# A change to a kernel

A Trainium2 kernel in raw Bass. Each change is traced through the code before it is run; then its result is given, and at the end why.

## The reference

~~~python
import numpy as np
import jax
import jax.numpy as jnp
def _softmax(x, axis=-1):
    return jax.nn.softmax(x, axis=axis)
def _gelu(x):
    return jax.nn.gelu(x, approximate=True)
def _silu(x):
    return jax.nn.silu(x)
def _sigmoid(x):
    return jax.nn.sigmoid(x)
def _layernorm(x, axis=-1, eps=1e-05):
    m = jnp.mean(x, axis=axis, keepdims=True)
    v = jnp.var(x, axis=axis, keepdims=True)
    return (x - m) / jnp.sqrt(v + eps)
def _scatter_add(tgt, idx, src, axis=0):
    return tgt.at[idx].add(src)
def _segment_sum(src, seg, n):
    return jax.ops.segment_sum(src, seg, n)
kernel_name = 'mk_cond_seq_d1_seqx_r2_1c7d14'
def setup_inputs(seed: int=0):
    np.random.seed(seed)
    _w = jnp.asarray
    def _rec_inputs():
        import jax
        import jax.numpy as jnp
        _rk = jax.random.key(seed)
        x = -0.0003929 + 0.9999 * jax.random.normal(jax.random.fold_in(_rk, 1), (4, 1024, 512), jnp.float32)
        _lenS = 1024 - jax.random.randint(jax.random.fold_in(_rk, 7), (4,), 0, max(1, 1024 // 4) + 1, jnp.int32)
        _lenS2 = 1024 - jax.random.randint(jax.random.fold_in(_rk, 8), (4,), 0, max(1, 1024 // 4) + 1, jnp.int32)
        cond_1024 = 0.00782532 + 1.00527 * jax.random.normal(jax.random.fold_in(_rk, 11), (4, 512), jnp.float32)
        return (x, cond_1024)
    x, cond_1024 = _rec_inputs()
    def _L0_cond_setup():
        import jax, jax.numpy as jnp
        import numpy as np
        B, L, D, P = (8, 1024, 512, 128)
        def _ln(x):
            m = x.mean(-1, keepdims=True)
            v = x.var(-1, keepdims=True)
            return (x - m) * jax.lax.rsqrt(v + 1e-05)
        def _s5(u, Lam_re, Lam_im, B_re, B_im, C_re, C_im, D_diag, log_step):
            Lam = Lam_re + 1j * Lam_im
            dt = jnp.exp(log_step)
            Lam_bar = jnp.exp(Lam * dt)
            Bc = B_re + 1j * B_im
            B_bar = ((Lam_bar - 1.0) / Lam)[:, None] * Bc
            Bu = jnp.einsum('bld,pd->blp', u.astype(B_bar.dtype), B_bar)
            A = jnp.broadcast_to(Lam_bar, Bu.shape)
            def binop(e1, e2):
                a1, b1 = e1
                a2, b2 = e2
                return (a1 * a2, a2 * b1 + b2)
            _, xs = jax.lax.associative_scan(binop, (A, Bu), axis=1)
            Cc = C_re + 1j * C_im
            return 2.0 * jnp.einsum('blp,dp->bld', xs, Cc).real + D_diag * u
        key = jax.random.key(seed)
        ks = jax.random.split(key, 16)
        inp = {'y': jax.random.normal(ks[0], (B, L, D), jnp.float32), 't': jax.random.normal(ks[1], (B, D), jnp.float32), 'Wm': jax.random.normal(ks[2], (D, 6 * D), jnp.float32) * 0.02, 'bm': jax.random.normal(ks[3], (6 * D,), jnp.float32) * 0.02, 'Lam_re': -0.5 * jnp.ones((P,), jnp.float32), 'Lam_im': jnp.pi * jnp.arange(P, dtype=jnp.float32), 'B_re': jax.random.normal(ks[4], (P, D), jnp.float32) / np.sqrt(D), 'B_im': jax.random.normal(ks[5], (P, D), jnp.float32) / np.sqrt(D), 'C_re': jax.random.normal(ks[6], (D, P), jnp.float32) / np.sqrt(P), 'C_im': jax.random.normal(ks[7], (D, P), jnp.float32) / np.sqrt(P), 'D_diag': jax.random.normal(ks[8], (D,), jnp.float32), 'log_step': jax.random.uniform(ks[9], (P,), jnp.float32, np.log(0.001), np.log(0.1)), 'Wc': jax.random.normal(ks[10], (D, 2 * D), jnp.float32) * 0.02, 'bc': jax.random.normal(ks[11], (2 * D,), jnp.float32) * 0.02, 'W1': jax.random.normal(ks[12], (D, 4 * D), jnp.float32) / np.sqrt(D), 'b1': jnp.zeros((4 * D,), jnp.float32), 'W2': jax.random.normal(ks[13], (4 * D, D), jnp.float32) / np.sqrt(4 * D) * 0.1, 'b2': jnp.zeros((D,), jnp.float32)}
        return inp
    _L0_cond_all = _L0_cond_setup()
    _L0_cond_in = {k: v for k, v in _L0_cond_all.items() if k in ('Wm', 'bm', 'Lam_re', 'Lam_im', 'B_re', 'B_im', 'C_re', 'C_im', 'D_diag', 'log_step', 'Wc', 'bc', 'W1', 'b1', 'W2', 'b2')}
    del _L0_cond_all
    return {'x': x, 'cond_1024': cond_1024, 'L0_cond_Wm': _L0_cond_in['Wm'], 'L0_cond_bm': _L0_cond_in['bm'], 'L0_cond_Lam_re': _L0_cond_in['Lam_re'], 'L0_cond_Lam_im': _L0_cond_in['Lam_im'], 'L0_cond_B_re': _L0_cond_in['B_re'], 'L0_cond_B_im': _L0_cond_in['B_im'], 'L0_cond_C_re': _L0_cond_in['C_re'], 'L0_cond_C_im': _L0_cond_in['C_im'], 'L0_cond_D_diag': _L0_cond_in['D_diag'], 'L0_cond_log_step': _L0_cond_in['log_step'], 'L0_cond_Wc': _L0_cond_in['Wc'], 'L0_cond_bc': _L0_cond_in['bc'], 'L0_cond_W1': _L0_cond_in['W1'], 'L0_cond_b1': _L0_cond_in['b1'], 'L0_cond_W2': _L0_cond_in['W2'], 'L0_cond_b2': _L0_cond_in['b2']}
def reference(x, cond_1024, L0_cond_Wm, L0_cond_bm, L0_cond_Lam_re, L0_cond_Lam_im, L0_cond_B_re, L0_cond_B_im, L0_cond_C_re, L0_cond_C_im, L0_cond_D_diag, L0_cond_log_step, L0_cond_Wc, L0_cond_bc, L0_cond_W1, L0_cond_b1, L0_cond_W2, L0_cond_b2):
    import jax
    import jax.numpy as jnp
    def _L0_cond_ref(y, t, Wm, bm, Lam_re, Lam_im, B_re, B_im, C_re, C_im, D_diag, log_step, Wc, bc, W1, b1, W2, b2):
        import jax, jax.numpy as jnp
        import numpy as np
        B, L, D, P = (8, 1024, 512, 128)
        def _ln(x):
            m = x.mean(-1, keepdims=True)
            v = x.var(-1, keepdims=True)
            return (x - m) * jax.lax.rsqrt(v + 1e-05)
        def _s5(u, Lam_re, Lam_im, B_re, B_im, C_re, C_im, D_diag, log_step):
            Lam = Lam_re + 1j * Lam_im
            dt = jnp.exp(log_step)
            Lam_bar = jnp.exp(Lam * dt)
            Bc = B_re + 1j * B_im
            B_bar = ((Lam_bar - 1.0) / Lam)[:, None] * Bc
            Bu = jnp.einsum('bld,pd->blp', u.astype(B_bar.dtype), B_bar)
            A = jnp.broadcast_to(Lam_bar, Bu.shape)
            def binop(e1, e2):
                a1, b1 = e1
                a2, b2 = e2
                return (a1 * a2, a2 * b1 + b2)
            _, xs = jax.lax.associative_scan(binop, (A, Bu), axis=1)
            Cc = C_re + 1j * C_im
            return 2.0 * jnp.einsum('blp,dp->bld', xs, Cc).real + D_diag * u
        mod = t @ Wm + bm
        shift_a, scale_a, gate_a, shift_ff, scale_ff, gate_ff = jnp.split(mod, 6, axis=-1)
        y_mod = _ln(y) * (1 + scale_a[:, None]) + shift_a[:, None]
        a_y = _s5(y_mod, Lam_re, Lam_im, B_re, B_im, C_re, C_im, D_diag, log_step)
        y = y + gate_a[:, None] * a_y
        cond = t @ Wc + bc
        scale_c, shift_c = jnp.split(cond, 2, axis=-1)
        y_norm = _ln(y) * (1 + scale_c[:, None]) + shift_c[:, None]
        y_mod = y_norm * (1 + scale_ff[:, None]) + shift_ff[:, None]
        h = jax.nn.gelu(y_mod @ W1 + b1)
        ff_y = h @ W2 + b2
        return y + gate_ff[:, None] * ff_y
    x = _L0_cond_ref(x, cond_1024, L0_cond_Wm, L0_cond_bm, L0_cond_Lam_re, L0_cond_Lam_im, L0_cond_B_re, L0_cond_B_im, L0_cond_C_re, L0_cond_C_im, L0_cond_D_diag, L0_cond_log_step, L0_cond_Wc, L0_cond_bc, L0_cond_W1, L0_cond_b1, L0_cond_W2, L0_cond_b2)
    return x
_drawn_inputs = setup_inputs
def setup_inputs(seed=0):
    import zlib
    import numpy as np
    out = dict(_drawn_inputs(seed))
    spreads = {'L0_cond_Lam_re': (-0.5, 0.6), 'L0_cond_b1': (0.0, 2.0), 'L0_cond_b2': (0.0, 0.1)}
    factors = {'L0_cond_Wc': 3.112, 'L0_cond_bc': 64.0}
    for name, (base, spread) in spreads.items():
        noise = np.random.default_rng([zlib.crc32(name.encode()), seed]).standard_normal(out[name].shape)
        drawn = base * np.exp(spread * noise) if base else spread * noise
        out[name] = jnp.asarray(drawn.astype(out[name].dtype))
    for name, factor in factors.items():
        out[name] = (out[name] * factor).astype(out[name].dtype)
    return out
~~~

## The kernel

This version passes the check below. Parts that the changes do not touch are left out, as marked.

~~~python
from contextlib import ExitStack
import numpy as np
import concourse.bass as bass
from concourse import mybir
F32 = mybir.dt.float32
F32R = mybir.dt.float32r
I32 = mybir.dt.int32
ALU = mybir.AluOpType
ACT = mybir.ActivationFunctionType
P = 128
BATCH, LEN, D = 4, 1024, 512
STATES = 128
TOK = 512
PER_SEQ = LEN // TOK
BLOCKS = BATCH * PER_SEQ
KD = D // P
HID = 4 * D
FT = HID // P
GROUP = 4
GROUPS = FT // GROUP
LAG = 2
EPS = 1e-5
MODS = 8
FIRST_MODS = 3
A1, S1, GA, GD, A2, S2, GB, G2 = (KD * i for i in range(8))
PARAMS = 8 * KD
SM_BIAS, SM_B1, SM_B2, SM_D, SM_RE, SM_IM, SM_STEP = 0, MODS * KD, MODS * KD + FT, MODS * KD + FT + KD, \
    MODS * KD + FT + 2 * KD, MODS * KD + FT + 2 * KD + 1, MODS * KD + FT + 2 * KD + 2
SMALLS = SM_STEP + 1
COARSE, FINE = TOK // 32, 32
ANGLES = COARSE + FINE
ROUND = 1.5 * 2.0 ** 23
# ... lines 33 to 37 left out
        part = float(np.ldexp(np.round(np.ldexp(m, b)), int(e) - b))
# ... lines 39 to 41 left out
LN2_PARTS = f32_parts(np.log(2.0), [12])
TWO_PI_PARTS = f32_parts(2 * np.pi, [10, 10])
EXP_TERMS = [1.0 / float(np.prod(np.arange(1, k + 1))) for k in range(9)]
SIN_TERMS = [(-1.0) ** k / float(np.prod(np.arange(1, 2 * k + 2))) for k in range(7)]
COS_TERMS = [(-1.0) ** k / float(np.prod(np.arange(1, 2 * k + 1))) for k in range(8)]
RSQRT_GUESS = 0x5F3759DF
def build(nc, x_in, cond_in, small_in, mod_in, b_in, c_in, w1_in, w2_in, out):
    with ExitStack() as ctx:
        def sb(name, shape, dt=F32):
            return ctx.enter_context(nc.sbuf_tensor(name, shape, dt))
        def raw(name, shape):
            with nc.sbuf_tensor(name, shape, F32) as t:
                return t
        def sem(name):
            return ctx.enter_context(nc.semaphore(name))
        w1_raw = raw("w1_raw", [P, GROUPS, KD, TOK])
        w1_lo = sb("w1_lo", [P, GROUPS, KD, TOK], F32R)
        w1_hi = sb("w1_hi", [P, GROUPS, KD, TOK], F32R)
        mod_w = raw("mod_w", [P, MODS, KD, D])
# ... lines 61 to 63 left out
        b_raw = raw("b_raw", [P, KD, 2, STATES])
        b_lo = sb("b_lo", [P, KD, 2, STATES], F32R)
        b_hi = sb("b_hi", [P, KD, 2, STATES], F32R)
        c_raw = raw("c_raw", [P, 2, D])
        c_lo = sb("c_lo", [P, 2, D], F32R)
        c_hi = sb("c_hi", [P, 2, D], F32R)
        y = sb("y", [P, 2, KD, TOK])
        t = sb("t", [P, KD, TOK])
        u2_hi = sb("u2_hi", [P, KD, TOK], F32R)
        u2_lo = sb("u2_lo", [P, KD, TOK], F32R)
        s_hi = sb("s_hi", [P, 2, TOK], F32R)
        s_lo = sb("s_lo", [P, 2, TOK], F32R)
        h_hi = sb("h_hi", [P, 2, TOK], F32R)
        h_lo = sb("h_lo", [P, 2, TOK], F32R)
        q = sb("q", [P, 2, TOK])
        r = sb("r", [P, TOK])
        small = sb("small", [P, SMALLS])
        cond = sb("cond", [P, KD, BATCH])
# ... lines 82 to 86 left out
        out_c, out_s = sb("out_c", [P, TOK]), sb("out_s", [P, TOK])
        in_c, in_s = sb("in_c", [P, TOK]), sb("in_s", [P, TOK])
        state = sb("state", [P, 2])
        col = sb("col", [P, 24])
        coli = sb("coli", [P, 1], I32)
        ramp_i = sb("ramp_i", [P, ANGLES], I32)
        ang = sb("ang", [P, 6, ANGLES])
        acc = [ctx.enter_context(nc.psum_tensor(f"acc{m}", [P, TOK], F32)) for m in range(KD)]
        hid = [ctx.enter_context(nc.psum_tensor(f"hid{m}", [P, TOK], F32)) for m in range(2)]
        aux = [ctx.enter_context(nc.psum_tensor(f"aux{m}", [P, TOK], F32)) for m in range(2)]
        mod_ps = acc[0]
        small_in_sem, cond_in_sem = sem("small_loaded"), sem("cond_loaded")
        mod_loaded = [sem(f"mod_loaded{c}") for c in range(MODS)]
        b_loaded, c_loaded = sem("b_loaded"), sem("c_loaded")
        w1_loaded = [sem(f"w1_loaded{g}") for g in range(GROUPS)]
        w2_loaded = [sem(f"w2_loaded{g}") for g in range(GROUPS)]
        x_loaded = [[sem(f"x_loaded{s}_{k}") for k in range(KD)] for s in range(2)]
        y_stored = [sem(f"y_stored{k}") for k in range(KD)]
        mean_w_set = sem("mean_w_set")
        mods_done = sem("mods_done")
        b_hi_done, c_hi_done, w1_hi_done, w2_hi_done = (sem(f"{n}_hi_done") for n in ("b", "c", "w1", "w2"))
        b_split, c_split, w1_split, w2_split = (sem(f"{n}_split") for n in ("b", "c", "w1", "w2"))
        table_step = sem("table_step")
        tables_pool = sem("tables_pool")
        table_dve = sem("table_dve")
        params_step = sem("params_step")
        half_sum = sem("half_sum")
# ... lines 114 to 139 left out
        NEWTON_FIRST, NEWTON = 1 + 3, 1 + 3 * 3
        ROT = 14
# ... lines 142 to 146 left out
            block(BLOCKS - 1, 1)
        is_last = lambda n: isinstance(n, int) and n == BLOCKS - 1
        is_first = lambda n: isinstance(n, int) and n == 0
        block = ctx.enter_context(nc.Block())
        @block.sync
        def _(sp):
            sp.dma_start(small[:], small_in).then_inc(small_in_sem, 16)
            sp.dma_start(cond[:], cond_in).then_inc(cond_in_sem, 16)
            def load_x(n, s):
                for k in range(KD):
                    if not (isinstance(n, int) and n < 2):
                        sp.wait_ge(y_stored[k], n * 16 - 16)
                    sp.dma_start(y[:, s, k, :], x_in[n, :, k, :]).then_inc(x_loaded[s][k], 16)
            def load_mod(c):
                sp.dma_start(mod_w[:, c], mod_in[c]).then_inc(mod_loaded[c], 16)
            load_x(0, 0)
            for c in range(FIRST_MODS):
                load_mod(c)
            sp.dma_start(b_raw[:], b_in).then_inc(b_loaded, 16)
            sp.dma_start(c_raw[:], c_in).then_inc(c_loaded, 16)
            for g in range(GROUPS):
                sp.dma_start(w1_raw[:, g], w1_in[g]).then_inc(w1_loaded[g], 16)
            for c in range(FIRST_MODS, MODS):
                load_mod(c)
            load_x(1, 1)
            for g in range(GROUPS):
                sp.wait_ge(mods_done, g + 1)
                sp.dma_start(w2_raw[:, g * GROUP:(g + 1) * GROUP], w2_in[:, g * GROUP:(g + 1) * GROUP])\
                    .then_inc(w2_loaded[g], 16)
            def io(n, s):
                for k in range(KD):
                    sp.wait_ge(y_out, n * KD + k + 1)
                    sp.dma_start(out[n, :, k, :], y[:, s, k, :]).then_inc(y_stored[k], 16)
            io(0, 0)
            load_x(2, 0)
# ... lines 182 to 192 left out
        def _(pool):
            nc.gpsimd.memset(mean_w[:], 1.0 / D).then_inc(mean_w_set, 1)
            steps = [0]
            def then(ins):
                steps[0] += 1
                ins.then_inc(table_step, 1)
                pool.wait_ge(table_step, steps[0])
            def ts(o, a, s1, s2, op0=ALU.mult, op1=ALU.add):
                then(nc.gpsimd.tensor_scalar(o, a, s1, s2, op0, op1))
            def tt(o, a, b, op):
                then(nc.gpsimd.tensor_tensor(o, a, b, op))
# ... lines 204 to 207 left out
            j = ang[:, 0]
            then(nc.gpsimd.tensor_copy(j, ramp_i[:]))
            pool.wait_ge(small_in_sem, 16)
            def exp(o, a, k, f, p):
                ts(p, a, -87.0, 88.0, ALU.max, ALU.min)
                ts(k, p, float(np.float32(1 / np.log(2.0))), ROUND)
                ts(k, k, ROUND, None, ALU.subtract, ALU.bypass)
                for part in LN2_PARTS:
                    ts(f, k, -part, None, ALU.mult, ALU.bypass)
                    tt(p, p, f, ALU.add)
                ts(f, p, EXP_TERMS[8], EXP_TERMS[7])
                for term in EXP_TERMS[6::-1]:
                    ts(f, f, p, term)
                ts(k, k, 127.0, 2.0 ** 23, ALU.add, ALU.mult)
                then(nc.gpsimd.tensor_copy(coli[:], k))
                tt(o, f, coli[:].bitcast(F32), ALU.mult)
            dt_c, r_c, th = c(0), c(1), c(2)
            exp(dt_c, step, c(3), c(4), c(5))
            tt(c(6), re, dt_c, ALU.mult)
            exp(r_c, c(6), c(3), c(4), c(5))
            tt(th, im, dt_c, ALU.mult)
            ts(c(3), th, float(np.float32(1 / (2 * np.pi))), ROUND)
            ts(c(3), c(3), ROUND, None, ALU.subtract, ALU.bypass)
# ... lines 231 to 244 left out
            ts(half, turns, float(np.float32(np.pi)), None, ALU.mult, ALU.bypass)
            w, sn, cs = ang[:, 2], ang[:, 3], ang[:, 4]
            tt(w, half, half, ALU.mult)
            for o, terms in ((sn, SIN_TERMS), (cs, COS_TERMS)):
                ts(o, w, terms[-1], terms[-2])
                for term in terms[-3::-1]:
                    tt(o, o, w, ALU.mult)
                    ts(o, o, term, None, ALU.add, ALU.bypass)
            tt(sn, sn, half, ALU.mult)
            tt(cs, cs, sn, ALU.mult)
            tt(sn, sn, sn, ALU.mult)
            ts(ang[:, 1], cs, 2.0, None, ALU.mult, ALU.bypass)
            ts(ang[:, 2], sn, -2.0, 1.0)
            tt(c(7), re, re, ALU.mult)
            tt(c(8), im, im, ALU.mult)
            tt(c(7), c(7), c(8), ALU.add)
            nc.gpsimd.memset(c(9), 0.0).then_inc(tables_pool, 1)
            for g in range(GROUPS):
                part = slice(g * GROUP, (g + 1) * GROUP)
                pool.wait_ge(w2_hi_done, g + 1)
                nc.gpsimd.tensor_tensor(w2_lo[:, part], w2_raw[:, part], w2_hi[:, part].bitcast(F32),
                                        ALU.subtract).then_inc(w2_split, 1)
        @block.tensor
        def _(pe):
            def product(dst, w_hi, w_lo, v_hi, v_lo, first, last):
                nc.tensor.matmul(dst, w_hi, v_hi, start=first, stop=False)
                nc.tensor.matmul(dst, w_hi, v_lo, start=False, stop=False)
                return nc.tensor.matmul(dst, w_lo, v_hi, start=False, stop=last)
            def modulation(c):
                pe.wait_ge(mod_loaded[c], 16)
                for kk in range(KD):
                    o = mod_ps[:, (c * KD + kk) * BATCH:(c * KD + kk + 1) * BATCH]
                    for k in range(KD):
                        last = nc.tensor.matmul(o, mod_w[:, c, k, kk * P:(kk + 1) * P], cond[:, k, :],
                                                start=(k == 0), stop=(k == KD - 1))
                last.then_inc(mods_done, 1)
            def mean(m, ln):
                pe.wait_ge(chunk_sum, m * 2 + ln + 1)
                nc.tensor.matmul(aux[0][:], mean_w[:], r[:], start=True, stop=True).then_inc(mean_ready, 1)
            def variance(m, ln):
                pe.wait_ge(square_sum, m * 2 + ln + 1)
                nc.tensor.matmul(aux[1][:], mean_w[:], r[:], start=True, stop=True).then_inc(var_ready, 1)
            def b_product(m, k):
                pe.wait_ge(u1_lo_done, m * KD + k + 1)
# ... lines 289 to 317 left out
            def w2_product(n, f, half):
# ... lines 319 to 322 left out
                for m in range(half * KD // 2, (half + 1) * KD // 2):
# ... lines 324 to 328 left out
                    if f == FT - 1:
                        last.then_inc(acc_done, 1)
                if half == 1 and f < FT - 1:
                    last.then_inc(w2_done, 1)
            pe.wait_ge(mean_w_set, 1)
            mean(0, 0)
            pe.wait_ge(cond_in_sem, 16)
            for c in range(FIRST_MODS):
                modulation(c)
            variance(0, 0)
            pe.wait_ge(b_split, 1)
            for k in range(KD):
                b_product(0, k)
            for c in range(FIRST_MODS, MODS):
                modulation(c)
            pe.wait_ge(c_split, 1)
            for mm in range(KD):
                c_product(0, mm)
            mean(0, 1)
            variance(0, 1)
            def front(m, f, quarter):
                at = (f, quarter)
                if at == (2, 3):
                    mean(m, 0)
# ... lines 353 to 388 left out
        def _(act):
            def copy(o, a):
                return nc.scalar.activation(o, a, ACT.Copy)
            def squares(m, ln):
                for k, o in enumerate((q[:, 0, :], q[:, 1, :], r[:], aux[1][:])):
                    act.wait_ge(centered, m * 2 * KD + ln * KD + k + 1)
                    nc.scalar.activation(o, t[:, k, :], ACT.Square).then_inc(squared, 1)
# ... lines 396 to 399 left out
            def s5_input(m, chunks):
                for k in chunks:
                    modulate(m, 0, k, A1, S1)
                    act.wait_ge(modulated, m * 2 * KD + k + 1)
                    if k >= 2:
                        act.wait_ge(b_done, m * KD + k - 1)
                    copy(s_hi[:, k % 2, :], t[:, k, :]).then_inc(u1_hi_done, 1)
# ... lines 407 to 409 left out
            def bias_y(m, s):
                for k in range(KD):
                    act.wait_ge(centered, m * 2 * KD + KD + k + 1)
                    nc.scalar.activation(y[:, s, k, :], y[:, s, k, :], ACT.Identity,
                                         bias=front_par[:, GB + k:GB + k + 1]).then_inc(y_biased, 1)
            def ff_input(m):
                for k in range(KD):
                    modulate(m, 1, k, A2, S2)
# ... lines 418 to 427 left out
            def hidden_hi(n, f):
                act.wait_ge(gelu_done, n * FT + f + 1)
                if f >= 2:
                    act.wait_ge(w2_done, n * (FT - 1) + f - 1)
                elif not is_first(n):
                    if f == 0:
                        act.wait_ge(w2_done, n * (FT - 1))
                    else:
                        act.wait_ge(acc_done, n * KD)
                copy(h_hi[:, f % 2, :], hid[f % 2][:]).then_inc(h_hi_done, 1)
            act.wait_ge(b_loaded, 16)
            copy(b_hi[:], b_raw[:]).then_inc(b_hi_done, 1)
            squares(0, 0)
            act.wait_ge(c_loaded, 16)
            copy(c_hi[:], c_raw[:]).then_inc(c_hi_done, 1)
            act.wait_ge(params_step, 3)
            s5_input(0, range(KD))
            for g in range(GROUPS):
                act.wait_ge(w1_loaded[g], 16)
                copy(w1_hi[:, g], w1_raw[:, g]).then_inc(w1_hi_done, 1)
            for c in range(2):
                states_hi(0, c)
            squares(0, 1)
            bias_y(0, 0)
            ff_input(0)
            ff_input_hi(0)
            act.wait_ge(mods_done, MODS)
            for g in range(GROUPS):
                part = slice(g * GROUP, (g + 1) * GROUP)
                act.wait_ge(w2_loaded[g], 16)
                copy(w2_hi[:, part], w2_raw[:, part]).then_inc(w2_hi_done, 1)
            def feed_forward(n, s):
                m = n + 1
# ... lines 461 to 484 left out
        def _(dve):
            def tt(o, a, b, op):
                return nc.vector.tensor_tensor(o, a, b, op)
            def add(o, a, b):
                return tt(o, a, b, ALU.add)
            def sub(o, a, b):
                return tt(o, a, b, ALU.subtract)
            def mul(o, a, b):
                return tt(o, a, b, ALU.mult)
            def low(o, whole, hi):
                return sub(o, whole, hi.bitcast(F32))
            def feature_sum(m, s, ln):
                for h in range(2):
                    if ln == 0:
                        for k in (2 * h, 2 * h + 1):
                            dve.wait_ge(x_loaded[s][k], (m - s) * 8 + 16)
                    else:
                        dve.wait_ge(y_mid, m * KD + 2 * h + 2)
                    add(q[:, h, :], y[:, s, 2 * h, :], y[:, s, 2 * h + 1, :]).then_inc(half_sum, 1)
                dve.wait_ge(half_sum, m * 4 + ln * 2 + 2)
                add(r[:], q[:, 0, :], q[:, 1, :]).then_inc(chunk_sum, 1)
            def center(m, s, ln):
                dve.wait_ge(mean_ready, m * 2 + ln + 1)
                for k in range(KD):
                    sub(t[:, k, :], y[:, s, k, :], aux[0][:]).then_inc(centered, 1)
                dve.wait_ge(squared, m * 2 * KD + ln * KD + 2)
                add(q[:, 0, :], q[:, 0, :], q[:, 1, :]).then_inc(square_pair, 1)
                dve.wait_ge(squared, m * 2 * KD + ln * KD + KD)
                add(r[:], r[:], aux[1][:]).then_inc(square_pair, 1)
                dve.wait_ge(square_pair, m * 4 + ln * 2 + 2)
                nc.vector.scalar_tensor_tensor(r[:], r[:], EPS * KD, q[:, 0, :], ALU.add, ALU.add)\
                    .then_inc(square_sum, 1)
# ... lines 517 to 519 left out
                def then(ins):
                    at[0] = at[0] + 1
                    ins.then_inc(newton, 1)
                    dve.wait_ge(newton, at[0])
# ... lines 524 to 531 left out
            def normalize(m, ln):
                for k in range(KD):
                    mul(t[:, k, :], t[:, k, :], r[:]).then_inc(normed, 1)
# ... lines 535 to 594 left out
            def output(n, s):
                for k in range(KD):
                    dve.wait_ge(acc_done, n * KD + k + 1)
                    dve.wait_ge(y_biased, n * KD + k + 1)
                    nc.vector.scalar_tensor_tensor(y[:, s, k, :], acc[k][:], gate_now[:, k:k + 1], y[:, s, k, :],
                                                   ALU.mult, ALU.add).then_inc(y_out, 1)
            def modulation(c, o, extra=0.0):
                ps = mod_ps[:, c * KD * BATCH:(c + 1) * KD * BATCH].rearrange("p (k b) -> p k b", b=BATCH)
                bias = small[:, SM_BIAS + c * KD:SM_BIAS + (c + 1) * KD].unsqueeze(2).to_broadcast([P, KD, BATCH])
                return nc.vector.scalar_tensor_tensor(o, ps, extra, bias, ALU.add, ALU.add)
            def wide(i):
                return small[:, i:i + KD].unsqueeze(2).to_broadcast([P, KD, BATCH])
            def par(i):
                return params[:, :, i:i + KD].rearrange("p b k -> p k b")
            feature_sum(0, 0, 0)
            center(0, 0, 0)
            dve.wait_ge(b_hi_done, 1)
            low(b_lo[:], b_raw[:], b_hi[:]).then_inc(b_split, 1)
            rsqrt(0, 0, 0)
            rsqrt(0, 0, 1)
            normalize(0, 0)
            dve.wait_ge(c_hi_done, 1)
            low(c_lo[:], c_raw[:], c_hi[:]).then_inc(c_split, 1)
            dve.wait_ge(mods_done, FIRST_MODS)
            modulation(0, par(S1))
            modulation(1, par(A1), 1.0)
            modulation(2, par(GA)).then_inc(params_step, 1)
            dve.wait_ge(params_step, 1)
            mul(par(GD), par(GA), wide(SM_D)).then_inc(params_step, 1)
            dve.wait_ge(params_step, 2)
            nc.vector.tensor_copy(front_par[:, 0:A2], params[:, 0, 0:A2]).then_inc(params_step, 1)
            dve.wait_ge(params_step, 3)
            s5_input_lo(0, 0, range(KD))
            dve.wait_ge(tables_pool, 1)
            def grid(i, coarse):
                if coarse:
                    return ang[:, i, 0:COARSE].unsqueeze(2).to_broadcast([P, COARSE, FINE])
                return ang[:, i, COARSE:ANGLES].unsqueeze(1).to_broadcast([P, COARSE, FINE])
            def as_grid(o):
                return o.rearrange("p (a b) -> p a b", b=FINE)
            steps = [0]
            def then(ins):
                steps[0] += 1
                ins.then_inc(table_dve, 1)
                dve.wait_ge(table_dve, steps[0])
            def c(i):
                return col[:, i:i + 1]
            mul(as_grid(out_c[:]), grid(2, True), grid(2, False)).then_inc(table_dve, 1)
            mul(as_grid(in_c[:]), grid(1, True), grid(1, False)).then_inc(table_dve, 1)
            mul(as_grid(out_s[:]), grid(1, True), grid(2, False)).then_inc(table_dve, 1)
            mul(as_grid(in_s[:]), grid(2, True), grid(1, False)).then_inc(table_dve, 1)
            steps[0] = 4
            dve.wait_ge(table_dve, 4)
            then(sub(out_c[:], out_c[:], in_c[:]))
            then(add(out_s[:], out_s[:], in_s[:]))
            re, im = small[:, SM_RE:SM_RE + 1], small[:, SM_IM:SM_IM + 1]
            then(nc.vector.reciprocal(c(10), c(7)))
            then(nc.vector.tensor_scalar(c(11), out_c[:, 0:1], c(1), 1.0, ALU.mult, ALU.subtract))
            then(mul(c(12), out_s[:, 0:1], c(1)))
            then(mul(c(13), c(12), im))
            then(nc.vector.scalar_tensor_tensor(c(13), c(11), re, c(13), ALU.mult, ALU.add))
            then(mul(c(14), c(11), im))
            then(nc.vector.scalar_tensor_tensor(c(14), c(12), re, c(14), ALU.mult, ALU.subtract))
            then(nc.vector.tensor_scalar(c(15), c(13), c(10), 2.0, ALU.mult, ALU.mult))
            then(nc.vector.tensor_scalar(c(16), c(14), c(10), 2.0, ALU.mult, ALU.mult))
            then(nc.vector.tensor_scalar(in_c[:], out_s[:], c(16), None, ALU.mult))
            then(nc.vector.scalar_tensor_tensor(in_c[:], out_c[:], c(15), in_c[:], ALU.mult, ALU.add))
            then(nc.vector.tensor_scalar(in_s[:], out_s[:], c(15), None, ALU.mult))
            then(nc.vector.scalar_tensor_tensor(in_s[:], out_c[:], c(16), in_s[:], ALU.mult, ALU.subtract))
            rotate_in(0)
            recur(0, True)
            rotate_out(0)
            for k in range(KD):
                residual(0, 0, k)
            feature_sum(0, 0, 1)
            for g in range(GROUPS):
                dve.wait_ge(w1_hi_done, g + 1)
                low(w1_lo[:, g], w1_raw[:, g], w1_hi[:, g]).then_inc(w1_split, 1)
            dve.wait_ge(mods_done, MODS)
            f1, s0, sh = (scratch[:, i] for i in range(3))
            modulation(4, f1, 1.0)
            modulation(6, par(A2), 1.0)
            modulation(7, s0)
            modulation(3, sh)
            modulation(5, par(G2)).then_inc(params_step, 1)
            dve.wait_ge(params_step, 4)
            mul(par(A2), par(A2), f1)
            mul(s0, s0, f1)
            mul(par(GB), par(G2), wide(SM_B2)).then_inc(params_step, 1)
            dve.wait_ge(params_step, 5)
            add(par(S2), s0, sh).then_inc(params_step, 1)
            dve.wait_ge(params_step, 6)
            nc.vector.tensor_copy(front_par[:, A2:PARAMS], params[:, 0, A2:PARAMS])
            nc.vector.tensor_copy(gate_now[:], params[:, 0, G2:G2 + KD]).then_inc(params_step, 1)
            center(0, 0, 1)
            rsqrt(0, 1, 0)
            rsqrt(0, 1, 1)
            normalize(0, 1)
            ff_input_lo(0)
            def feed_forward(n, s):
# ... lines 695 to 748 left out
def kernel(x, cond_1024, L0_cond_Wm, L0_cond_bm, L0_cond_Lam_re, L0_cond_Lam_im, L0_cond_B_re, L0_cond_B_im,
# ... lines 750 to 753 left out
    def rows(a, last):
        return np.asarray(a).reshape(-1, P, last).transpose(1, 0, 2)
    def cols(a):
        return np.asarray(a).reshape(-1, P).T
# ... lines 758 to 760 left out
    arrays = {
        "h_x": x_blocks.reshape(BLOCKS, P, KD, TOK),
        "h_cond": rows(np.asarray(cond_1024).T, BATCH),
        "h_small": np.concatenate([cols(L0_cond_bm), cols(L0_cond_bc), cols(L0_cond_b1), cols(L0_cond_b2),
                                    cols(L0_cond_D_diag), cols(L0_cond_Lam_re), cols(L0_cond_Lam_im),
                                    cols(L0_cond_log_step)], axis=1),
        "h_mod": np.concatenate([wm, wc], axis=0),
        "h_b": np.stack([rows(np.asarray(L0_cond_B_re).T, P), rows(np.asarray(L0_cond_B_im).T, P)], axis=2),
        "h_c": np.stack([np.asarray(L0_cond_C_re).T, np.asarray(L0_cond_C_im).T], axis=1),
# ... lines 770 to 774 left out
    args = [nc.dram_tensor(k, a.shape, F32, kind="ExternalInput").ap() for k, a in arrays.items()]
    out = nc.dram_tensor("out_y", (BLOCKS, P, KD, TOK), F32, kind="ExternalOutput").ap()
# ... lines 777 to 781 left out
~~~

## The check

Each version is built for the chip and then run in the instruction-level simulator with its race detector on. The run must end, and the outputs must be finite and agree with the reference within bounds. A version can fail by a data race, a semaphore race, a deadlock, NaN or inf, wrong values, a read of memory that it has not written, or a refusal by the build. The simulator fills memory that was never written with NaN and refuses most reads of bytes that still belong to an earlier tile.

## Change 1, to the kernel above

~~~diff
--- before.py
+++ after.py
@@ -21,12 +21,14 @@
 LAG = 2
 EPS = 1e-5
 MODS = 8
+MOD_ORDER = (1, 0, 2, 3, 4, 5, 6, 7)
 FIRST_MODS = 3
 A1, S1, GA, GD, A2, S2, GB, G2 = (KD * i for i in range(8))
 PARAMS = 8 * KD
 SM_BIAS, SM_B1, SM_B2, SM_D, SM_RE, SM_IM, SM_STEP = 0, MODS * KD, MODS * KD + FT, MODS * KD + FT + KD, \
     MODS * KD + FT + 2 * KD, MODS * KD + FT + 2 * KD + 1, MODS * KD + FT + 2 * KD + 2
-SMALLS = SM_STEP + 1
+SM_UNIT = SM_STEP + 1
+SMALLS = SM_UNIT + BATCH
 COARSE, FINE = TOK // 32, 32
 ANGLES = COARSE + FINE
 ROUND = 1.5 * 2.0 ** 23
@@ -69,10 +71,12 @@
         c_hi = sb("c_hi", [P, 2, D], F32R)
         y = sb("y", [P, 2, KD, TOK])
         t = sb("t", [P, KD, TOK])
+        mod_rows = raw("mod_rows", [P, MODS, D])
         u2_hi = sb("u2_hi", [P, KD, TOK], F32R)
         u2_lo = sb("u2_lo", [P, KD, TOK], F32R)
         s_hi = sb("s_hi", [P, 2, TOK], F32R)
         s_lo = sb("s_lo", [P, 2, TOK], F32R)
+        table_tmp = raw("table_tmp", [P, TOK])
         h_hi = sb("h_hi", [P, 2, TOK], F32R)
         h_lo = sb("h_lo", [P, 2, TOK], F32R)
         q = sb("q", [P, 2, TOK])
@@ -94,7 +98,7 @@
         acc = [ctx.enter_context(nc.psum_tensor(f"acc{m}", [P, TOK], F32)) for m in range(KD)]
         hid = [ctx.enter_context(nc.psum_tensor(f"hid{m}", [P, TOK], F32)) for m in range(2)]
         aux = [ctx.enter_context(nc.psum_tensor(f"aux{m}", [P, TOK], F32)) for m in range(2)]
-        mod_ps = acc[0]
+        mod_ps = hid[1]
         small_in_sem, cond_in_sem = sem("small_loaded"), sem("cond_loaded")
         mod_loaded = [sem(f"mod_loaded{c}") for c in range(MODS)]
         b_loaded, c_loaded = sem("b_loaded"), sem("c_loaded")
@@ -103,11 +107,15 @@
         x_loaded = [[sem(f"x_loaded{s}_{k}") for k in range(KD)] for s in range(2)]
         y_stored = [sem(f"y_stored{k}") for k in range(KD)]
         mean_w_set = sem("mean_w_set")
+        mod_product = sem("mod_product")
+        mod_copied = sem("mod_copied")
         mods_done = sem("mods_done")
         b_hi_done, c_hi_done, w1_hi_done, w2_hi_done = (sem(f"{n}_hi_done") for n in ("b", "c", "w1", "w2"))
         b_split, c_split, w1_split, w2_split = (sem(f"{n}_split") for n in ("b", "c", "w1", "w2"))
         table_step = sem("table_step")
-        tables_pool = sem("tables_pool")
+        dt_ready = sem("dt_ready")
+        radius_ready = sem("radius_ready")
+        tables_ready = sem("tables_ready")
         table_dve = sem("table_dve")
         params_step = sem("params_step")
         half_sum = sem("half_sum")
@@ -147,6 +155,21 @@
             block(BLOCKS - 1, 1)
         is_last = lambda n: isinstance(n, int) and n == BLOCKS - 1
         is_first = lambda n: isinstance(n, int) and n == 0
+        def exponential(engine, then, o, a, k, f, p):
+            def ts(o, a, s1, s2, op0=ALU.mult, op1=ALU.add):
+                then(engine.tensor_scalar(o, a, s1, s2, op0, op1))
+            ts(p, a, -87.0, 88.0, ALU.max, ALU.min)
+            ts(k, p, float(np.float32(1 / np.log(2.0))), ROUND)
+            ts(k, k, ROUND, None, ALU.subtract, ALU.bypass)
+            for part in LN2_PARTS:
+                ts(f, k, -part, None, ALU.mult, ALU.bypass)
+                then(engine.tensor_tensor(p, p, f, ALU.add))
+            ts(f, p, EXP_TERMS[8], EXP_TERMS[7])
+            for term in EXP_TERMS[6::-1]:
+                ts(f, f, p, term)
+            ts(k, k, 127.0, 2.0 ** 23, ALU.add, ALU.mult)
+            then(engine.tensor_copy(coli[:], k))
+            then(engine.tensor_tensor(o, f, coli[:].bitcast(F32), ALU.mult))
         block = ctx.enter_context(nc.Block())
         @block.sync
         def _(sp):
@@ -159,18 +182,25 @@
                     sp.dma_start(y[:, s, k, :], x_in[n, :, k, :]).then_inc(x_loaded[s][k], 16)
             def load_mod(c):
                 sp.dma_start(mod_w[:, c], mod_in[c]).then_inc(mod_loaded[c], 16)
+            def load_w1(g):
+                sp.dma_start(w1_raw[:, g], w1_in[g]).then_inc(w1_loaded[g], 16)
             load_x(0, 0)
-            for c in range(FIRST_MODS):
+            for c in MOD_ORDER[:2]:
                 load_mod(c)
             sp.dma_start(b_raw[:], b_in).then_inc(b_loaded, 16)
+            for c in MOD_ORDER[2:4]:
+                load_mod(c)
             sp.dma_start(c_raw[:], c_in).then_inc(c_loaded, 16)
+            load_mod(MOD_ORDER[4])
+            load_w1(0)
+            for c in MOD_ORDER[5:]:
+                load_mod(c)
+            load_w1(1)
+            load_x(1, 1)
+            for g in range(2, GROUPS):
+                load_w1(g)
             for g in range(GROUPS):
-                sp.dma_start(w1_raw[:, g], w1_in[g]).then_inc(w1_loaded[g], 16)
-            for c in range(FIRST_MODS, MODS):
-                load_mod(c)
-            load_x(1, 1)
-            for g in range(GROUPS):
-                sp.wait_ge(mods_done, g + 1)
+                sp.wait_ge(mod_product, MOD_ORDER.index(g) + 1)
                 sp.dma_start(w2_raw[:, g * GROUP:(g + 1) * GROUP], w2_in[:, g * GROUP:(g + 1) * GROUP])\
                     .then_inc(w2_loaded[g], 16)
             def io(n, s):
@@ -208,23 +238,9 @@
             j = ang[:, 0]
             then(nc.gpsimd.tensor_copy(j, ramp_i[:]))
             pool.wait_ge(small_in_sem, 16)
-            def exp(o, a, k, f, p):
-                ts(p, a, -87.0, 88.0, ALU.max, ALU.min)
-                ts(k, p, float(np.float32(1 / np.log(2.0))), ROUND)
-                ts(k, k, ROUND, None, ALU.subtract, ALU.bypass)
-                for part in LN2_PARTS:
-                    ts(f, k, -part, None, ALU.mult, ALU.bypass)
-                    tt(p, p, f, ALU.add)
-                ts(f, p, EXP_TERMS[8], EXP_TERMS[7])
-                for term in EXP_TERMS[6::-1]:
-                    ts(f, f, p, term)
-                ts(k, k, 127.0, 2.0 ** 23, ALU.add, ALU.mult)
-                then(nc.gpsimd.tensor_copy(coli[:], k))
-                tt(o, f, coli[:].bitcast(F32), ALU.mult)
             dt_c, r_c, th = c(0), c(1), c(2)
-            exp(dt_c, step, c(3), c(4), c(5))
-            tt(c(6), re, dt_c, ALU.mult)
-            exp(r_c, c(6), c(3), c(4), c(5))
+            exponential(nc.gpsimd, then, dt_c, step, c(3), c(4), c(5))
+            nc.gpsimd.memset(c(9), 0.0).then_inc(dt_ready, 1)
             tt(th, im, dt_c, ALU.mult)
             ts(c(3), th, float(np.float32(1 / (2 * np.pi))), ROUND)
             ts(c(3), c(3), ROUND, None, ALU.subtract, ALU.bypass)
@@ -245,20 +261,62 @@
             ts(half, turns, float(np.float32(np.pi)), None, ALU.mult, ALU.bypass)
             w, sn, cs = ang[:, 2], ang[:, 3], ang[:, 4]
             tt(w, half, half, ALU.mult)
-            for o, terms in ((sn, SIN_TERMS), (cs, COS_TERMS)):
-                ts(o, w, terms[-1], terms[-2])
-                for term in terms[-3::-1]:
-                    tt(o, o, w, ALU.mult)
-                    ts(o, o, term, None, ALU.add, ALU.bypass)
+            def step_of(ins):
+                steps[0] += 1
+                ins.then_inc(table_step, 1)
+                pool.wait_ge(table_step, steps[0] - 1)
+            step_of(nc.gpsimd.tensor_scalar(cs, w, COS_TERMS[-1], COS_TERMS[-2], ALU.mult, ALU.add))
+            step_of(nc.gpsimd.tensor_scalar(sn, w, SIN_TERMS[-1], SIN_TERMS[-2], ALU.mult, ALU.add))
+            for sin_term, cos_term in zip(SIN_TERMS[-3::-1], COS_TERMS[-3:0:-1]):
+                step_of(nc.gpsimd.tensor_tensor(cs, cs, w, ALU.mult))
+                step_of(nc.gpsimd.tensor_tensor(sn, sn, w, ALU.mult))
+                step_of(nc.gpsimd.tensor_scalar(cs, cs, cos_term, None, ALU.add, ALU.bypass))
+                step_of(nc.gpsimd.tensor_scalar(sn, sn, sin_term, None, ALU.add, ALU.bypass))
+            tt(cs, cs, w, ALU.mult)
+            ts(cs, cs, COS_TERMS[0], None, ALU.add, ALU.bypass)
             tt(sn, sn, half, ALU.mult)
             tt(cs, cs, sn, ALU.mult)
             tt(sn, sn, sn, ALU.mult)
             ts(ang[:, 1], cs, 2.0, None, ALU.mult, ALU.bypass)
             ts(ang[:, 2], sn, -2.0, 1.0)
-            tt(c(7), re, re, ALU.mult)
-            tt(c(8), im, im, ALU.mult)
-            tt(c(7), c(7), c(8), ALU.add)
-            nc.gpsimd.memset(c(9), 0.0).then_inc(tables_pool, 1)
+            def grid(i, coarse):
+                if coarse:
+                    return ang[:, i, 0:COARSE].unsqueeze(2).to_broadcast([P, COARSE, FINE])
+                return ang[:, i, COARSE:ANGLES].unsqueeze(1).to_broadcast([P, COARSE, FINE])
+            def as_grid(o):
+                return o.rearrange("p (a b) -> p a b", b=FINE)
+            def side(o, a, b, op):
+                steps[0] += 1
+                nc.gpsimd.tensor_tensor(o, a, b, op).then_inc(table_step, 1)
+            side(as_grid(out_c[:]), grid(2, True), grid(2, False), ALU.mult)
+            side(as_grid(in_c[:]), grid(1, True), grid(1, False), ALU.mult)
+            side(as_grid(out_s[:]), grid(1, True), grid(2, False), ALU.mult)
+            tt(as_grid(in_s[:]), grid(2, True), grid(1, False), ALU.mult)
+            side(out_c[:], out_c[:], in_c[:], ALU.subtract)
+            tt(out_s[:], out_s[:], in_s[:], ALU.add)
+            pool.wait_ge(radius_ready, 1)
+            ts(c(11), out_c[:, 0:1], r_c, 1.0, ALU.mult, ALU.subtract)
+            tt(c(12), out_s[:, 0:1], r_c, ALU.mult)
+            side(c(13), c(11), re, ALU.mult)
+            side(c(14), c(12), im, ALU.mult)
+            side(c(15), c(12), re, ALU.mult)
+            tt(c(16), c(11), im, ALU.mult)
+            side(c(13), c(13), c(14), ALU.add)
+            tt(c(15), c(15), c(16), ALU.subtract)
+            ts(c(17), c(13), c(10), 2.0, ALU.mult, ALU.mult)
+            ts(c(18), c(15), c(10), 2.0, ALU.mult, ALU.mult)
+            ts(in_c[:], out_c[:], c(17), None, ALU.mult, ALU.bypass)
+            ts(in_s[:], out_s[:], c(18), None, ALU.mult, ALU.bypass)
+            tt(in_c[:], in_c[:], in_s[:], ALU.add)
+            ts(in_s[:], out_s[:], c(17), None, ALU.mult, ALU.bypass)
+            ts(table_tmp[:], out_c[:], c(18), None, ALU.mult, ALU.bypass)
+            nc.gpsimd.tensor_tensor(in_s[:], in_s[:], table_tmp[:], ALU.subtract).then_inc(tables_ready, 1)
+            pool.wait_ge(c_hi_done, 1)
+            nc.gpsimd.tensor_tensor(c_lo[:], c_raw[:], c_hi[:].bitcast(F32), ALU.subtract).then_inc(c_split, 1)
+            for g in range(GROUPS):
+                pool.wait_ge(w1_hi_done, g + 1)
+                nc.gpsimd.tensor_tensor(w1_lo[:, g], w1_raw[:, g], w1_hi[:, g].bitcast(F32),
+                                        ALU.subtract).then_inc(w1_split, 1)
             for g in range(GROUPS):
                 part = slice(g * GROUP, (g + 1) * GROUP)
                 pool.wait_ge(w2_hi_done, g + 1)
@@ -270,13 +328,22 @@
                 nc.tensor.matmul(dst, w_hi, v_hi, start=first, stop=False)
                 nc.tensor.matmul(dst, w_hi, v_lo, start=False, stop=False)
                 return nc.tensor.matmul(dst, w_lo, v_hi, start=False, stop=last)
-            def modulation(c):
+            def modulation(i):
+                c = MOD_ORDER[i]
+                if i >= KD:
+                    pe.wait_ge(mod_copied, i - KD + 1)
                 pe.wait_ge(mod_loaded[c], 16)
+                for k in range(KD):
+                    last = nc.tensor.matmul(acc[i % KD][0:BATCH, :], cond[:, k, :], mod_w[:, c, k, :],
+                                            start=(k == 0), stop=(k == KD - 1))
+                last.then_inc(mod_product, 1)
+            def turn(i):
+                c = MOD_ORDER[i]
+                pe.wait_ge(mod_copied, i + 1)
                 for kk in range(KD):
-                    o = mod_ps[:, (c * KD + kk) * BATCH:(c * KD + kk + 1) * BATCH]
-                    for k in range(KD):
-                        last = nc.tensor.matmul(o, mod_w[:, c, k, kk * P:(kk + 1) * P], cond[:, k, :],
-                                                start=(k == 0), stop=(k == KD - 1))
+                    last = nc.tensor.matmul(mod_ps[:, (c * KD + kk) * BATCH:(c * KD + kk + 1) * BATCH],
+                                            mod_rows[0:BATCH, c, kk * P:(kk + 1) * P],
+                                            small[0:BATCH, SM_UNIT:SM_UNIT + BATCH], start=True, stop=True)
                 last.then_inc(mods_done, 1)
             def mean(m, ln):
                 pe.wait_ge(chunk_sum, m * 2 + ln + 1)
@@ -333,19 +400,31 @@
             pe.wait_ge(mean_w_set, 1)
             mean(0, 0)
             pe.wait_ge(cond_in_sem, 16)
-            for c in range(FIRST_MODS):
-                modulation(c)
+            modulation(0)
             variance(0, 0)
+            modulation(1)
+            pe.wait_ge(small_in_sem, 16)
+            turn(0)
+            modulation(2)
+            turn(1)
+            modulation(3)
+            turn(2)
             pe.wait_ge(b_split, 1)
             for k in range(KD):
                 b_product(0, k)
-            for c in range(FIRST_MODS, MODS):
-                modulation(c)
+            turn(3)
+            modulation(4)
+            modulation(5)
+            turn(4)
             pe.wait_ge(c_split, 1)
             for mm in range(KD):
                 c_product(0, mm)
+            modulation(6)
             mean(0, 1)
+            modulation(7)
             variance(0, 1)
+            for i in (5, 6, 7):
+                turn(i)
             def front(m, f, quarter):
                 at = (f, quarter)
                 if at == (2, 3):
@@ -435,23 +514,39 @@
                     else:
                         act.wait_ge(acc_done, n * KD)
                 copy(h_hi[:, f % 2, :], hid[f % 2][:]).then_inc(h_hi_done, 1)
+            def mod_row(i):
+                act.wait_ge(mod_product, i + 1)
+                copy(mod_rows[0:BATCH, MOD_ORDER[i], :], acc[i % KD][0:BATCH, :]).then_inc(mod_copied, 1)
+            def w1_part(g):
+                act.wait_ge(w1_loaded[g], 16)
+                copy(w1_hi[:, g], w1_raw[:, g]).then_inc(w1_hi_done, 1)
+            squares(0, 0)
             act.wait_ge(b_loaded, 16)
             copy(b_hi[:], b_raw[:]).then_inc(b_hi_done, 1)
-            squares(0, 0)
+            mod_row(0)
+            mod_row(1)
+            mod_row(2)
+            act.wait_ge(params_step, 3)
+            s5_input(0, range(KD))
             act.wait_ge(c_loaded, 16)
             copy(c_hi[:], c_raw[:]).then_inc(c_hi_done, 1)
-            act.wait_ge(params_step, 3)
-            s5_input(0, range(KD))
-            for g in range(GROUPS):
-                act.wait_ge(w1_loaded[g], 16)
-                copy(w1_hi[:, g], w1_raw[:, g]).then_inc(w1_hi_done, 1)
+            mod_row(3)
+            w1_part(0)
+            mod_row(4)
+            mod_row(5)
+            w1_part(1)
             for c in range(2):
                 states_hi(0, c)
+            w1_part(2)
+            mod_row(6)
             squares(0, 1)
-            bias_y(0, 0)
+            mod_row(7)
+            w1_part(3)
+            act.wait_ge(params_step, 7)
             ff_input(0)
             ff_input_hi(0)
-            act.wait_ge(mods_done, MODS)
+            bias_y(0, 0)
+            act.wait_ge(mod_product, MODS)
             for g in range(GROUPS):
                 part = slice(g * GROUP, (g + 1) * GROUP)
                 act.wait_ge(w2_loaded[g], 16)
@@ -606,15 +701,27 @@
                 return small[:, i:i + KD].unsqueeze(2).to_broadcast([P, KD, BATCH])
             def par(i):
                 return params[:, :, i:i + KD].rearrange("p b k -> p k b")
+            steps = [0]
+            def then(ins):
+                steps[0] += 1
+                ins.then_inc(table_dve, 1)
+                dve.wait_ge(table_dve, steps[0])
+            def c(i):
+                return col[:, i:i + 1]
+            re, im = small[:, SM_RE:SM_RE + 1], small[:, SM_IM:SM_IM + 1]
+            dve.wait_ge(small_in_sem, 16)
+            then(mul(c(7), re, re))
+            then(mul(c(8), im, im))
+            then(add(c(7), c(7), c(8)))
+            then(nc.vector.reciprocal(c(10), c(7)))
             feature_sum(0, 0, 0)
             center(0, 0, 0)
-            dve.wait_ge(b_hi_done, 1)
-            low(b_lo[:], b_raw[:], b_hi[:]).then_inc(b_split, 1)
+            dve.wait_ge(dt_ready, 1)
+            then(mul(c(6), re, c(0)))
+            exponential(nc.vector, then, c(1), c(6), c(19), c(20), c(21))
+            nc.vector.memset(c(22), 0.0).then_inc(radius_ready, 1)
             rsqrt(0, 0, 0)
             rsqrt(0, 0, 1)
-            normalize(0, 0)
-            dve.wait_ge(c_hi_done, 1)
-            low(c_lo[:], c_raw[:], c_hi[:]).then_inc(c_split, 1)
             dve.wait_ge(mods_done, FIRST_MODS)
             modulation(0, par(S1))
             modulation(1, par(A1), 1.0)
@@ -624,52 +731,20 @@
             dve.wait_ge(params_step, 2)
             nc.vector.tensor_copy(front_par[:, 0:A2], params[:, 0, 0:A2]).then_inc(params_step, 1)
             dve.wait_ge(params_step, 3)
+            normalize(0, 0)
+            dve.wait_ge(b_hi_done, 1)
+            low(b_lo[:], b_raw[:], b_hi[:]).then_inc(b_split, 1)
             s5_input_lo(0, 0, range(KD))
-            dve.wait_ge(tables_pool, 1)
-            def grid(i, coarse):
-                if coarse:
-                    return ang[:, i, 0:COARSE].unsqueeze(2).to_broadcast([P, COARSE, FINE])
-                return ang[:, i, COARSE:ANGLES].unsqueeze(1).to_broadcast([P, COARSE, FINE])
-            def as_grid(o):
-                return o.rearrange("p (a b) -> p a b", b=FINE)
-            steps = [0]
-            def then(ins):
-                steps[0] += 1
-                ins.then_inc(table_dve, 1)
-                dve.wait_ge(table_dve, steps[0])
-            def c(i):
-                return col[:, i:i + 1]
-            mul(as_grid(out_c[:]), grid(2, True), grid(2, False)).then_inc(table_dve, 1)
-            mul(as_grid(in_c[:]), grid(1, True), grid(1, False)).then_inc(table_dve, 1)
-            mul(as_grid(out_s[:]), grid(1, True), grid(2, False)).then_inc(table_dve, 1)
-            mul(as_grid(in_s[:]), grid(2, True), grid(1, False)).then_inc(table_dve, 1)
-            steps[0] = 4
-            dve.wait_ge(table_dve, 4)
-            then(sub(out_c[:], out_c[:], in_c[:]))
-            then(add(out_s[:], out_s[:], in_s[:]))
-            re, im = small[:, SM_RE:SM_RE + 1], small[:, SM_IM:SM_IM + 1]
-            then(nc.vector.reciprocal(c(10), c(7)))
-            then(nc.vector.tensor_scalar(c(11), out_c[:, 0:1], c(1), 1.0, ALU.mult, ALU.subtract))
-            then(mul(c(12), out_s[:, 0:1], c(1)))
-            then(mul(c(13), c(12), im))
-            then(nc.vector.scalar_tensor_tensor(c(13), c(11), re, c(13), ALU.mult, ALU.add))
-            then(mul(c(14), c(11), im))
-            then(nc.vector.scalar_tensor_tensor(c(14), c(12), re, c(14), ALU.mult, ALU.subtract))
-            then(nc.vector.tensor_scalar(c(15), c(13), c(10), 2.0, ALU.mult, ALU.mult))
-            then(nc.vector.tensor_scalar(c(16), c(14), c(10), 2.0, ALU.mult, ALU.mult))
-            then(nc.vector.tensor_scalar(in_c[:], out_s[:], c(16), None, ALU.mult))
-            then(nc.vector.scalar_tensor_tensor(in_c[:], out_c[:], c(15), in_c[:], ALU.mult, ALU.add))
-            then(nc.vector.tensor_scalar(in_s[:], out_s[:], c(15), None, ALU.mult))
-            then(nc.vector.scalar_tensor_tensor(in_s[:], out_c[:], c(16), in_s[:], ALU.mult, ALU.subtract))
+            dve.wait_ge(tables_ready, 1)
             rotate_in(0)
             recur(0, True)
             rotate_out(0)
             for k in range(KD):
                 residual(0, 0, k)
             feature_sum(0, 0, 1)
-            for g in range(GROUPS):
-                dve.wait_ge(w1_hi_done, g + 1)
-                low(w1_lo[:, g], w1_raw[:, g], w1_hi[:, g]).then_inc(w1_split, 1)
+            center(0, 0, 1)
+            rsqrt(0, 1, 0)
+            rsqrt(0, 1, 1)
             dve.wait_ge(mods_done, MODS)
             f1, s0, sh = (scratch[:, i] for i in range(3))
             modulation(4, f1, 1.0)
@@ -686,9 +761,6 @@
             dve.wait_ge(params_step, 6)
             nc.vector.tensor_copy(front_par[:, A2:PARAMS], params[:, 0, A2:PARAMS])
             nc.vector.tensor_copy(gate_now[:], params[:, 0, G2:G2 + KD]).then_inc(params_step, 1)
-            center(0, 0, 1)
-            rsqrt(0, 1, 0)
-            rsqrt(0, 1, 1)
             normalize(0, 1)
             ff_input_lo(0)
             def feed_forward(n, s):
@@ -763,7 +835,7 @@
         "h_cond": rows(np.asarray(cond_1024).T, BATCH),
         "h_small": np.concatenate([cols(L0_cond_bm), cols(L0_cond_bc), cols(L0_cond_b1), cols(L0_cond_b2),
                                     cols(L0_cond_D_diag), cols(L0_cond_Lam_re), cols(L0_cond_Lam_im),
-                                    cols(L0_cond_log_step)], axis=1),
+                                    cols(L0_cond_log_step), np.eye(P, BATCH, dtype=np.float32)], axis=1),
         "h_mod": np.concatenate([wm, wc], axis=0),
         "h_b": np.stack([rows(np.asarray(L0_cond_B_re).T, P), rows(np.asarray(L0_cond_B_im).T, P)], axis=2),
         "h_c": np.stack([np.asarray(L0_cond_C_re).T, np.asarray(L0_cond_C_im).T], axis=1),
~~~

### Trace

1. Hunks in order.
- Constants: `MOD_ORDER`, `SM_UNIT`; `small` gains 4 columns.
- Buffers: `mod_rows` [P,8,512] ahead of `u2_hi`; `table_tmp` [P,512] ahead of `h_hi`.
- `mod_ps` moves from `acc[0]` to `hid[1]`.
- Semaphores: `mod_product`, `mod_copied`, `dt_ready`, `radius_ready`, `tables_ready` come in; `tables_pool` goes.
- `exponential` is shared by two engines.
- Sync: loads reordered; the w2 loads wait on `mod_product`.
- GpSimd: the second exponential leaves, polynomials interleave, and `out_c`, `out_s`, `in_c`, `in_s`, `c_lo`, `w1_lo` arrive.
- PE: `modulation(i)` into `acc[i % 4]`, then `turn(i)` into `hid[1]`.
- ScalarE: `mod_row`, `w1_part`, later `bias_y`.
- VectorE: radius and reciprocal come early; table, `c_lo` and `w1_lo` blocks go.
- Host: `np.eye(P, BATCH)` is appended.

2. Does `mod_rows` overlap live data? `raw` leaves its `with` before returning, so the following tensors take its bytes: 8*512*4 = 16 KiB, exactly `u2_hi` plus `u2_lo` at 8 KiB each. ScalarE writes `u2_hi` only after `act.wait_ge(params_step, 7)`. The seventh increment is the `gate_now` copy, after `dve.wait_ge(mods_done, MODS)`, hence after all eight turns read `mod_rows`. VectorE's `ff_input_lo` also follows that wait. Closed by those two waits.

3. `table_tmp` is 2 KiB over `h_hi[:, 0]`. Its last read increments `tables_ready`, VectorE waits for it before `rotate_in(0)`, and the first `h_hi` write comes after block 0's feed-forward input. This alias is ordered. Both raws add no space of their own.

4. Modulation shapes: `cond[:, k, :]` is [128,4] stationary, `mod_w[:, c, k, :]` is [128,512] moving, output [4,512], 2 KiB, one bank. Contraction over k matches the old orientation. `turn` takes `mod_rows[0:4, c, 128 columns]` against the 4x4 unit and yields [128,4], as the old layout had. The unit rows 0..3 come from `np.eye(P, BATCH)`, landed by `pe.wait_ge(small_in_sem, 16)`. Each `turn` matmul is a complete group, so clearing the bank's bits harms nothing: the Trainium skill's PSUM page says the bits are cleared, not the data.

5. Bank reuse: i=0..3 fill `acc[0..3]`; i=4 waits `mod_copied` 1; i=7 waits 4. `mod_row(i)` waits `mod_product` i+1. On `hid[1]`, turns 0, 1, 2 produce c=1, 0, 2, and VectorE waits for 3. Could turn(3) write while VectorE reads chunks 0..2? PE first waits `b_split` 1, which VectorE increments after its `params_step` 3 wait. The second group of reads follows all eight turns. No collision. The target banks of `b_product` and `c_product` are left out.

6. The w2 loads: group g covers one 8 KiB piece, and index(g)+1 gives 2, 1, 3, 4 for g=0..3, the count when chunk g's product is finished. `w2_hi` waits `mod_product` 8. The exact declarations between `mod_w` and `b_raw` are left out.

7. Is there a cycle? PE turns 0..2 need `mod_row(0..2)`, which follow `squares(0,0)`. `s5_input` needs `params_step` 3, which needs `mods_done` 3. `mod_row(3)` finds `mod_product` 4 already given. `c_product` needs `c_split`, which needs the GpSimd table, which needs `radius_ready`; VectorE gives that before waiting on modulations. `modulation(6)` follows `c_product`, and `mod_row(6)` follows `states_hi`. VectorE's wait for `mods_done` 8 comes after `center` and `rsqrt`; `center` releases `squares(0,1)`, which `mod_row(7)` follows. No cycle appears in the printed lines.

8. The shared `coli`: GpSimd finishes its exponential with full waits and then increments `dt_ready`; VectorE waits before touching `coli` or c(0). VectorE uses c(19..21) as temporaries, separate from c(3..5). c(10) and c(1) are complete before `radius_ready` 1. GpSimd lines between the angle setup and `half` are left out.

9. `step_of` lag: after instruction N+1 it waits for N, so the next `cs` operation sees a finished `cs`. The zip pairs sine indices 4..0 with cosine 5..1, five each, and `COS_TERMS[0]` is added after. The final `tt(cs, ...)` waits for everything. Only independent results are in flight between waits.

10. `side` groups: three grid products plus one `tt` wait for all four; the subtraction and addition pair ends in a full wait. c(13..16) are complete before `c(13)+c(14)` and `c(15)-c(16)`. Every same-engine dependency gets a wait.

11. Does the moved table compute the same values? Let a+ib be twice (Lam_bar-1)/Lam, with C=`out_c`, S=`out_s`.
- Old: c(15)=a from c(11)*re+c(12)*im; c(16)=b from c(12)*re-c(11)*im.
- New: c(17)=a, c(18)=b by the same differences.
- `in_c` old: C*c(15)+S*c(16) = Ca+Sb. New: C*c(17)+S*c(18) = Ca+Sb. Equal.
- `in_s` old: first S*a, then `scalar_tensor_tensor(in_s[:], out_c[:], c(16), in_s[:], ALU.mult, ALU.subtract)` = C*b - S*a.
- `in_s` new: `in_s` = S*a, `table_tmp` = C*b, then `tensor_tensor(in_s[:], in_s[:], table_tmp[:], ALU.subtract)` = S*a - C*b.

12. Is that sign taken up elsewhere? (a+ib)(C-iS) has imaginary part Cb-Sa, the old value. `rotate_in`, the consumer, has no line in the diff, and neither have `recur`, `rotate_out` or `residual`. Operand order is consistent: `sub(o, a, b)` is a-b, and c(11)=x*r-1 relies on the first operand being the minuend. Every `in_s` value is therefore negated. With a=1, b=0, C=0.8, S=0.6, the old value is -0.6 and the new one 0.6. The input rotation uses a conjugated factor, the recurrence gets wrong states, and the error reaches `a_y` through gates in every block.

13. Remaining places. GpSimd overwrites `w1_lo` in the bytes of `w1_raw` only after `w1_hi_done`, and `c_lo` after `c_hi_done`. `bias_y` comes later but still before `output`, which waits `y_biased`. GpSimd's new operands are all SBUF.

14. Weighing: the ordering and aliases close on their waits. The negated `in_s` is met on every schedule, stays finite, and alters all outputs materially. The forecast is wrong values.

Verdict before the run: it gives wrong values (chance of passing: 5 in 100).

### Result

The version gave wrong values.

~~~text
output 0 (4, 1024, 512): relative error 1.250e-01 (under 2e-2 is asked for); farthest at (3, 272, 52): 1.9503746032714844 for 0.18784330785274506
~~~

## Trying a fix

Step 11 found it: the new last `in_s` line subtracts `table_tmp` from `in_s`, negating the old table. The finite relative error 1.250e-01 against 2e-2, with 1.9503746032714844 for 0.18784330785274506 at (3, 272, 52), fits the wrong rotation. This repair makes `table_tmp` the minuend.

~~~diff
--- before.py
+++ after.py
@@ -311,5 +311,5 @@
             ts(in_s[:], out_s[:], c(17), None, ALU.mult, ALU.bypass)
             ts(table_tmp[:], out_c[:], c(18), None, ALU.mult, ALU.bypass)
-            nc.gpsimd.tensor_tensor(in_s[:], in_s[:], table_tmp[:], ALU.subtract).then_inc(tables_ready, 1)
+            nc.gpsimd.tensor_tensor(in_s[:], table_tmp[:], in_s[:], ALU.subtract).then_inc(tables_ready, 1)
             pool.wait_ge(c_hi_done, 1)
             nc.gpsimd.tensor_tensor(c_lo[:], c_raw[:], c_hi[:].bitcast(F32), ALU.subtract).then_inc(c_split, 1)
~~~

With the operands swapped, `in_s` becomes C*b - S*a, exactly the old table, while buffers, waits and counts stay as they are. The moved subtractions `out_c - in_c` and `c(15) - c(16)` already match the old order. What remains is a second numeric fault behind the first, for example in the modulation columns of `hid[1]` if a left-out line also uses that bank; the printed lines make that unlikely. Chance of passing: 93 in 100.

The patched version passed the check.

The run confirms that the operand order of the last `in_s` subtraction was the fault; no chip ran the patched version. The patch cures it: one instruction changes, with no wait added and nothing of the change given up.

## Why change 1 failed

The rule comes from the code: its own `sub(o, a, b)` form means a minus b, and the sign is fixed by the kernel that passed. There one fused line, `scalar_tensor_tensor(in_s[:], out_c[:], c(16), in_s[:], ALU.mult, ALU.subtract)`, kept the `out_c` product as minuend. This is plain arithmetic, the same on every schedule, so a chip would be harmed too (not run).

The trace in hindsight. The trace's forecast was right, and by the real cause. Step 11 decided it by expanding both forms of `in_s`; step 12 recounts correctly, -0.6 before and 0.6 after for a=1, b=0, C=0.8, S=0.6. One phrase in step 11 is false: "by the same differences". `c(17)` comes from a sum, `side(c(13), c(13), c(14), ALU.add)`; `c(18)` comes from a difference. The values stated for both are still right. Step 12 also puts the gate in the wrong place: in the reference `a_y` itself is wrong before any gate, and `gate_a` then carries its error into `y`.

Steps 5, 6, 8 and 12 rest partly on left-out lines: product target banks, the declarations beside `mod_w`, the angle setup and `rotate_in`. The patched version keeps all other lines, so the check accepts their aliases, waits and left-out parts in the simulator; that settles nothing about a chip.

To carry over. When a fused `scalar_tensor_tensor` ending in a subtract is split into separate products and a `tensor_tensor` subtract, write out which product was the minuend before and which is now, since the first product stored need not be the first operand.
